# A change to a kernel

A Trainium2 kernel in raw Bass. Each change is traced through the code before it is run; then its result is given, and at the end why.

## The inputs

From the reference program:

~~~python
kernel_name = 'mk_cond_seq_d2_seqx_r8_2ebdb4'
~~~

The reference program's inputs, by name, type and shape:

~~~text
x: float32 [8, 128, 144]
cond_1152: float32 [8, 144]
L0_cond_W_qkv: float32 [144, 432]
L0_cond_b_qkv: float32 [432]
L0_cond_W_proj: float32 [144, 144]
L0_cond_b_proj: float32 [144]
L0_cond_W_fc1: float32 [144, 576]
L0_cond_b_fc1: float32 [576]
L0_cond_W_fc2: float32 [576, 144]
L0_cond_b_fc2: float32 [144]
L0_cond_W_ada: float32 [144, 864]
L0_cond_b_ada: float32 [864]
L1_cond_qkv_w: float32 [144, 432]
L1_cond_qkv_b: float32 [432]
L1_cond_out_w: float32 [144, 144]
L1_cond_out_b: float32 [144]
L1_cond_w1: float32 [144, 576]
L1_cond_b1: float32 [576]
L1_cond_w2: float32 [576, 144]
L1_cond_b2: float32 [144]
L1_cond_ada_w: float32 [144, 864]
L1_cond_ada_b: float32 [864]
~~~

## The kernel

This version passes the check below. Parts that the changes do not touch are left out, as marked.

~~~python
import concourse.bass as bass
from concourse import mybir
from contextlib import ExitStack
def dit_two_blocks(nc, x, cond_t, w_ada, w_qkv, w_proj, w_fc1, w_fc2, marks, out):
    F32 = mybir.dt.float32
    F32R = mybir.dt.float32r
    ALU = mybir.AluOpType
    ACT = mybir.ActivationFunctionType
    AX = mybir.AxisListType
    B, T, C = x.shape
    L = w_qkv.shape[0]
    P = 128
    H = 16
    D = C // H
    R = C - P
    F = w_fc1.shape[2]
    MT = -(-F // P)
    FR = F - (MT - 1) * P
    HP = P // 4
    G = H // 4
    GB = 4
    NG = B // GB
    BANK = 512
    HALF = H * T // 2
    ODD = D + 1
    EPS = 1e-6
    SCALE = 1.0 / 3.0
    ADA = 6 * C
    AC = ADA // 4
    LO_R, HI_R, ONES, LO_A = C, C + R, C + 2 * R, 2 * P
    MAX_HI, MAX_LO = 3 * D, 3 * D + 1
    ctx = ExitStack()
    with ctx:
        def sb(name, shape, dt=F32):
            return ctx.enter_context(nc.sbuf_tensor(name, shape, dt))
        def sem(name):
            return ctx.enter_context(nc.semaphore(name))
        X = sb("X", [P, B, C])
# ... lines 39 to 69 left out
        HS = sb("HS", [P, 2, 3 * P], F32R)
        HT = sb("HT", [P, 3, T], F32R)
        HTM = sb("HTM", [P, NG, 3, GB * T], F32R)
        QK = sb("QK", [P, 3, 2 * (H * HP + 3 * D)], F32R)
        V = sb("V", [P, 4, H * HP])
        KT = sb("KT", [P, 3, G * T], F32R)
# ... lines 76 to 79 left out
        OT = sb("OT", [P, 2 * T])
# ... lines 81 to 86 left out
        GE = sb("GE", [P, NG, MT, GB * T])
        S1 = ctx.enter_context(nc.psum_tensor("S1", [P, 2 * BANK], F32))
        S2 = ctx.enter_context(nc.psum_tensor("S2", [P, 2 * BANK], F32))
        b4, b5, b6, b7 = (ctx.enter_context(nc.psum_tensor(f"bank{i}", [P, BANK], F32)) for i in (4, 5, 6, 7))
# ... lines 91 to 93 left out
        ada_dram = nc.dram_tensor("ada_scratch", (L, HP, ADA), F32, kind="Internal").ap()
# ... lines 95 to 154 left out
        t5_done = sem("t5_done")
        o_evac = sem("o_evac")
        proj_done = sem("proj_done")
        mul_done = sem("mul_done")
        x1_done = sem("x1_done")
        fc1_done = sem("fc1_done")
# ... lines 161 to 164 left out
        def fc2_bank(l, b):
            return b7 if l == L - 1 and b % 2 else b4
        def s1_bank(b, half):
            return S2 if b == 0 and half == 1 else S1
        def heads(ap):
            return ap.rearrange("p (h r) -> p h r", r=HP)
        def plane(n, k):
            return QK[:, n % 3, k * (H * HP + 2 * D):k * (H * HP + 2 * D) + H * HP]
        def both(n, q_at, k_at, columns):
            step = H * HP + 2 * D + k_at - q_at
            pair = QK[:, n % 3, q_at:q_at + 2 * step].rearrange("p (k c) -> p k c", k=2)[:, :, 0:H * HP]
            return pair.rearrange("p k (h r) -> p k h r", r=HP)[:, :, :, 0:columns]
        def by_row(ap):
            return ap.rearrange("p (g j r) -> p j g r", r=HP, g=G)
        FIRST, LAST = -3, B + 1
        def norms(i):
            if i < B - 4:
                return [i + 3]
            return {B - 4: [B - 1, B], B: [i + 4, i + 5], B + 1: [i + 5]}.get(i, [i + 4])
        def split_norms(i):
            return (norms(i), []) if i == B else (norms(i)[0:1], norms(i)[1:])
        FIRST_NORMS = 3
        def k_on_scalar(b):
            return b > GB
        def transposes(i):
            return norms(i - 1) if i > FIRST else []
        block = ctx.enter_context(nc.Block())
        @block.sync
        def _(sp):
            def load(to, frm, s):
                sp.dma_start(to, frm).then_inc(s, 16)
            def load_split(raw, w, l, n, s):
                load(raw[:, 0, 0:n], w[l, 0:P, :], s)
                load(raw[0:w.shape[1] - P, 1, 0:n], w[l, P:, :], s)
            def load_ada(l, half):
                cols = slice(half * 3 * C, (half + 1) * 3 * C)
                load(wada[:, l, 0, cols], w_ada[l, 0:P, cols], wada_in[2 * l + half])
            def store_ada(l):
                sp.wait_ge(ada_ready, l + 1)
                load(ada_dram[l, :, :].rearrange("b (g c) -> g b c", g=4), ada[:, l, :], ada_out[l])
            def load_mods(mod, l, b0, b1, half, s):
                load(mod[:, b0:b1, :],
                     ada_dram[l, b0:b1, half * 3 * C:(half + 1) * 3 * C].partition_broadcast(P), s)
            def load_qkv(l):
                if l > 0:
                    sp.wait_ge(wq_ready, l)
                    sp.wait_ge(wq_rest_ready, 1)
                load_split(raw_q, w_qkv, l, 3 * C, raw_q_in)
            def load_proj(l):
                if l > 0:
                    sp.wait_ge(proj_done, B * l)
                else:
                    sp.wait_ge(wp_cleared, 1)
                load(wp[:, 0, :], w_proj[l, 0:P, :], wp_in)
                load(wp[0:R + 1, 1, :], w_proj[l, P:C + 1, :], wp_in)
            def load_fc1(l):
                if l > 0:
                    sp.wait_ge(w1_ready, l)
                load_split(raw_1, w_fc1, l, F, raw_1_in)
            def load_fc2(l):
                if l > 0:
                    sp.wait_ge(fc2_done, B * l)
                load(w2[:, 0:MT - 1, :], w_fc2[l, 0:(MT - 1) * P, :].rearrange("(m p) c -> p m c", p=P), w2_in)
                load(w2[0:FR + 1, MT - 1, :], w_fc2[l, (MT - 1) * P:F + 1, :], w2_in)
            def load_mod1(l):
                sp.wait_ge(ada_out[l], 16)
                if l > 0:
                    sp.wait_ge(mul_done, B * (l - 1) + GB)
                for k, (b0, b1) in enumerate(((0, 2), (2, 4), (4, B))):
                    if l > 0 and b1 == B:
                        sp.wait_ge(mul_done, B * l)
                    load_mods(MOD1, l, b0, b1, 0, mod1_in[k])
            def load_mod2(l, pair):
                if l > 0 and pair == 0:
                    sp.wait_ge(mul2_done, B * l)
                load_mods(MOD2, l, 2 * pair, 2 * pair + 2, 1, mod2_in[pair])
# ... lines 241 to 277 left out
        def _(pool):
            steps, masks = [0], [0]
            def link(ins):
                steps[0] += 1
                ins.then_inc(pool_step, 1)
                pool.wait_ge(pool_step, steps[0])
            def low_weights(l, part, raw, w, n, hi, ready, first=0, end=None):
                pieces = [slice(c, min(c + P, n)) for c in range(0, n, P)][first:end]
                if part == 0:
                    pool.wait_ge(hi, 2 * l + 1)
                    for c in pieces:
                        last = nc.gpsimd.tensor_scalar(split_lo[:, c], split_hi[:, c].bitcast(F32), low_row, 1.0,
                                                       ALU.mult, ALU.mult)
                    last.then_inc(masked, 1)
                elif part == 1:
                    masks[0] += 1
                    pool.wait_ge(masked, masks[0])
                    for c in pieces:
                        nc.gpsimd.tensor_tensor(w[:, 2, c], raw[:, 1, c], split_lo[:, c], ALU.subtract)
                else:
                    pool.wait_ge(hi, 2 * l + 2)
                    for c in pieces:
                        last = nc.gpsimd.tensor_tensor(w[:, 1, c], raw[:, 0, c], w[:, 0, c].bitcast(F32), ALU.subtract)
                    if end is None:
                        last.then_inc(ready, 1)
            def low_weights_first():
                n = 3 * C
                pool.wait_ge(wq_hi, 1)
                for c in range(0, n, C):
                    last = nc.gpsimd.tensor_tensor(wq[:, 1, c:c + C], raw_q[:, 0, c:c + C], wq[:, 0, c:c + C].bitcast(F32),
                                                   ALU.subtract)
                last.then_inc(wq_ready, 1)
            def inv_std(q):
                pool.wait_ge(stats_done, q + 1)
                link(nc.gpsimd.tensor_scalar(veps[:, q % 2:q % 2 + 1], mv[:, q % 2, 1:2], 1.0, EPS, ALU.mult, ALU.add))
                nc.gpsimd.tensor_tensor(rstd[:, q % 2:q % 2 + 1], veps[:, q % 2:q % 2 + 1], mhalf[:],
                                        ALU.pow).then_inc(rstd_done, 1)
            def modulate(q, l, b):
                k = slice(q % 2, q % 2 + 1)
                pool.wait_ge(rstd_done, q + 1)
                link(nc.gpsimd.tensor_scalar(shift0[:, k], mv[:, q % 2, 0:1], rstd[:, k], -1.0, ALU.mult, ALU.mult))
                link(nc.gpsimd.tensor_scalar(h1[:], X[:, b, :], rstd[:, k], shift0[:, k], ALU.mult, ALU.add))
                pool.wait_ge(mod1_in[min(b // 2, 2)], 16 * (l + 1))
                link(nc.gpsimd.tensor_tensor(h2[:], h1[:], MOD1[:, b, C:2 * C], ALU.mult))
                nc.gpsimd.tensor_tensor(hf[:, q % 2, :], h2[:], MOD1[:, b, 0:C], ALU.add).then_inc(h_ready, 1)
            def low_part(q):
                hs, h = HS[:, q % 2, :], hf[:, q % 2, :]
                pool.wait_ge(hs_hi, q + 1)
                nc.gpsimd.tensor_tensor(hs[:, LO_A:LO_A + P], h[:, 0:P], hs[:, 0:P].bitcast(F32), ALU.subtract)
                nc.gpsimd.tensor_tensor(hs[:, LO_R:LO_R + R], h[:, P:C], hs[:, P:C].bitcast(F32), ALU.subtract)
                nc.gpsimd.tensor_copy(hs[:, HI_R:HI_R + R], hs[:, P:C].bitcast(F32)).then_inc(hs_lo, 1)
            def add_residual(n, b):
                pool.wait_ge(mul_done, n + 1)
                nc.gpsimd.tensor_tensor(X[:, b, :], X[:, b, :], tmp[:, n % 2, :], ALU.add).then_inc(x1_done, 1)
            def slot(l, i):
                q0, n = 2 * B * l, B * l + i
                for q in norms(i):
                    inv_std(q0 + q)
                for q in norms(i):
                    if q < B:
                        modulate(q0 + q, l, q)
                for q in norms(i):
                    low_part(q0 + q)
                if 0 <= i - 2 < B:
                    add_residual(n - 2, i - 2)
                if 6 <= i < 9 and l + 1 < L:
                    low_weights(l + 1, i - 6, raw_q, wq, 3 * C, wq_hi, wq_ready)
                if l == 0 and i == 1:
                    low_weights(0, 2, raw_1, w1[:, 0, :, :], MT * P, w1_hi, w1_ready, 0, 3)
                if l == 0 and i == 2:
                    low_weights(0, 2, raw_1, w1[:, 0, :, :], MT * P, w1_hi, w1_ready, 3)
                if l == 0 and i == 3:
                    nc.gpsimd.memset(GE[:, :, MT - 1, :], 1.0).then_inc(pool_cleared, 1)
            nc.gpsimd.memset(mhalf[:], -0.5).then_inc(mhalf_set, 1)
            for l in range(L):
                nc.gpsimd.memset(wada[:, l, 1, :], 0.0).then_inc(wada_cleared, 1)
            link(nc.gpsimd.memset(V[:], 0.0))
            nc.gpsimd.memset(V[:].rearrange("p a (h r) -> p (a h) r", r=HP)[:, :, D:D + 1], 1.0).then_inc(pool_cleared, 1)
            inv_std(0)
            low_weights_first()
            inv_std(1)
            low_part(1)
            inv_std(2)
            pool.wait_ge(const_in, 16)
            low_weights(0, 0, raw_1, w1[:, 0, :, :], MT * P, w1_hi, w1_ready)
            low_part(2)
            low_weights(0, 1, raw_1, w1[:, 0, :, :], MT * P, w1_hi, w1_ready)
            slot(0, 0)
            for l in range(L):
                for i in range(1 if l == 0 else 0, LAST + 1):
                    slot(l, i)
                inv_std(2 * B * (l + 1) - 1)
                if l + 1 < L:
                    for i in range(FIRST, 0):
                        slot(l + 1, i)
        @block.scalar
        def _(act):
            def high_weights(part, l, raw, w, n, arrived, hi):
                act.wait_ge(arrived, 32 * (l + 1))
                if part == 0:
                    if hi is w1_hi:
                        act.wait_ge(wq_rest_ready, 1)
                        act.wait_ge(masked, 2 * l)
                    else:
                        act.wait_ge(masked, l)
                    nc.scalar.copy(split_hi[:, 0:n], raw[:, 1, 0:n]).then_inc(hi, 1)
                else:
                    nc.scalar.copy(w[:, 0, 0:n], raw[:, 0, 0:n]).then_inc(hi, 1)
            def high_part(q):
                act.wait_ge(h_ready, q + 1)
                if q >= 2:
                    act.wait_ge(t1_done, q - 1)
                nc.scalar.copy(HS[:, q % 2, 0:C], hf[:, q % 2, :]).then_inc(hs_hi, 1)
            def evac_ht(q, n):
                act.wait_ge(t1_done, q + 1)
                if n > 0:
                    act.wait_ge(qkv_done, n)
                nc.scalar.copy(HT[:].rearrange("p k t -> p (k t)"), b5[:, 0:3 * T]).then_inc(ht_evac, 1)
            def split_qkv(n):
                act.wait_ge(qkv_done, n + 1)
                if n >= 3:
                    act.wait_ge(t3_done, n - 2)
                if n >= 4:
                    act.wait_ge(pv_done[1], n - 3)
                src = b5[:, 0:2 * C].rearrange("p (k h d) -> p k h d", d=D, k=2)
                nc.scalar.copy(both(n, 0, D, 2 * D).rearrange("p k h (s d) -> p k h s d", d=D),
                               src.unsqueeze(3).broadcast_to([P, 2, H, 2, D]))
                nc.scalar.copy(heads(V[:, n % 4, :])[:, :, 0:D],
                               b5[:, 2 * C:3 * C].rearrange("p (h d) -> p h d", d=D)).then_inc(split_done, 1)
            def evac_kt(n):
                act.wait_ge(tk_done, n + 1)
                if n >= 3:
                    act.wait_ge(s2_done[1], n - 2)
                nc.scalar.copy(KT[:, n % 3, :], b6[:]).then_inc(kt_evac, 1)
            def evac_q1(n):
                act.wait_ge(tq_done, n + 1)
                if n >= 2:
                    act.wait_ge(s1_done[1], n - 1)
                nc.scalar.copy(Q1T[:, n % 2, :], b7[:]).then_inc(q1_evac, 1)
            def evac_q2(n):
                act.wait_ge(t3_done, n + 1)
                if n > 0:
                    act.wait_ge(s2_done[1], n)
                nc.scalar.copy(Q2T[:], b6[:]).then_inc(q2_evac, 1)
            def exp_half(n, half):
                act.wait_ge(s2_done[half], n + 1)
                if n > 0:
                    act.wait_ge(pv_done[half], n)
                nc.scalar.activation(Pr[:, half * HALF:(half + 1) * HALF], S2[:], ACT.Exp,
                                     scale=SCALE).then_inc(exp_done[half], 1)
            def evac_ot(n):
                act.wait_ge(pv_done[1], n + 1)
                if n > 0:
                    act.wait_ge(t4_done, n)
                nc.scalar.copy(OT[:], b7[:, 0:2 * T]).then_inc(ot_evac, 1)
            def evac_o(n):
                act.wait_ge(t5_done, n + 1)
                if n > 0:
                    act.wait_ge(proj_done, n)
                nc.scalar.copy(oT[:].rearrange("p k t -> p (k t)"), b4[:, 0:2 * T]).then_inc(o_evac, 1)
            def evac_htm(q, n):
                act.wait_ge(t1_done, q + 1)
                gg, g, c = n // GB, n // GB % NG, n % GB * T
                if gg >= NG:
                    act.wait_ge(fc1_done, MT * (gg - 1))
                nc.scalar.copy(HTM[:, g, :, c:c + T],
                               b5[:, 0:3 * T].rearrange("p (k t) -> p k t", k=3)).then_inc(ht_evac, 1)
            def gelu(gg, g, m):
                act.wait_ge(fc1_done, MT * gg + m + 1)
                if gg >= NG:
                    act.wait_ge(fc2_done, GB * (gg - 1))
                if gg == 0 and m == MT - 1:
                    act.wait_ge(pool_cleared, 2)
                rows = P if m < MT - 1 else FR
                nc.scalar.activation(GE[0:rows, g, m, :], fc1_bank[(MT * g + m) % 4][0:rows, :],
                                     ACT.Gelu_apprx_tanh).then_inc(gelu_done, 1)
            def finish_ada(l):
                act.wait_ge(ada_mm, l + 1)
                nc.scalar.copy(ada[:, l, :], ada_bank[l][:, 0:AC]).then_inc(ada_ready, 1)
            def slot(l, i):
                q0, n0 = 2 * B * l, B * l
                if l == 0 and i == 1:
                    exp_half(n0, 0)
                if 0 <= i + 1 < B and k_on_scalar(i + 1):
                    evac_kt(n0 + i + 1)
                for q in transposes(i)[0:1]:
                    if q < B:
                        evac_ht(q0 + q, n0 + q)
                    else:
                        evac_htm(q0 + q, n0 + q - B)
                if i == LAST:
                    nc.scalar.activation(table[:], mhalf[:], ACT.Gelu_apprx_tanh)
                if 0 <= i + 1 < B:
                    evac_q1(n0 + i + 1)
                if l > 0 and i in (-2, -1):
                    high_weights(i + 2, l, raw_1, w1[:, l, :, :], MT * P, raw_1_in, w1_hi)
                if i in (6, 7) and l + 1 < L:
                    if i == 6:
                        act.wait_ge(qkv_done, n0 + B)
                    high_weights(i - 6, l + 1, raw_q, wq, 3 * C, raw_q_in, wq_hi)
                if 0 <= i - 1 < B and (l > 0 or i > 1):
                    exp_half(n0 + i - 1, 0)
                if 0 <= i + 2 < B:
                    split_qkv(n0 + i + 2)
                if 0 <= i - 2 < B:
                    evac_o(n0 + i - 2)
                for q in split_norms(i)[0]:
                    high_part(q0 + q)
                if l > 0 and i == 0:
                    nc.scalar.activation(table[:], mhalf[:], ACT.Exp)
                if 0 <= i - 1 < B:
                    exp_half(n0 + i - 1, 1)
                if 0 <= i < B:
                    evac_q2(n0 + i)
                for q in transposes(i)[1:]:
                    evac_htm(q0 + q, n0 + q - B)
                if 0 <= i - 1 < B:
                    evac_ot(n0 + i - 1)
                for q in split_norms(i)[1]:
                    high_part(q0 + q)
                if i == LAST:
                    for m in range(3):
                        gelu(NG * l, 0, m)
            nc.scalar.dma_start(cT[:, 0, :], cond_t[0:P, :]).then_inc(cond_in, 16)
            act.wait_ge(cleared, 1)
            nc.scalar.dma_start(cT[0:R, 1, :], cond_t[P:C, :]).then_inc(cond_in, 16)
            act.wait_ge(mhalf_set, 1)
            nc.scalar.activation(table[:], mhalf[:], ACT.Exp)
            nc.scalar.dma_start(consts[:], marks).then_inc(const_in, 16)
            act.wait_ge(cond_in, 32)
            nc.scalar.activation(ce[:], cT[:], ACT.Exp, scale=-1.0).then_inc(silu_e, 1)
            for part in (1, 0):
                high_weights(part, 0, raw_q, wq, 3 * C, raw_q_in, wq_hi)
            act.wait_ge(dve_cleared, 1)
            high_part(0)
            finish_ada(0)
            evac_ht(0, 0)
            high_part(1)
            act.wait_ge(pool_cleared, 1)
            split_qkv(0)
            high_weights(0, 0, raw_1, w1[:, 0, :, :], MT * P, raw_1_in, w1_hi)
            evac_q1(0)
            evac_ht(1, 1)
            high_part(2)
            high_weights(1, 0, raw_1, w1[:, 0, :, :], MT * P, raw_1_in, w1_hi)
            split_qkv(1)
            finish_ada(1)
            evac_q1(1)
            evac_ht(2, 2)
            evac_q2(0)
            split_qkv(2)
            high_part(3)
            for l in range(L):
                for i in range(1 if l == 0 else 0, LAST + 1):
                    slot(l, i)
                q0, n0 = 2 * B * l + B, B * l
                gelu(NG * l, 0, 3)
                high_part(q0 + B - 1)
                gelu(NG * l, 0, 4)
                evac_htm(q0 + B - 2, n0 + B - 2)
                evac_htm(q0 + B - 1, n0 + B - 1)
                for m in range(MT):
                    gelu(NG * l + 1, 1, m)
# ... lines 541 to 543 left out
        def _(dve):
            steps = [0]
            def link(ins):
                steps[0] += 1
                ins.then_inc(dve_step, 1)
                dve.wait_ge(dve_step, steps[0])
            def norm_stats(q, b):
                if q >= 2:
                    dve.wait_ge(h_ready, q - 1)
                link(nc.vector.bn_stats(bst[:, q % 2, :], X[:, b, :]))
                nc.vector.bn_aggr(mv[:, q % 2, :], bst[:, q % 2, :]).then_inc(stats_done, 1)
            def scale_mlp(q, l, b):
                dve.wait_ge(stats_done, q + 1)
                dve.wait_ge(mod2_in[b // 2], 16 * (l + 1))
                nc.vector.scalar_tensor_tensor(out=h1m[:, q % 2, :], in0=X[:, b, :], scalar=mv[:, q % 2, 0:1],
                                               in1=MOD2[:, b, C:2 * C],
                                               op0=ALU.subtract, op1=ALU.mult).then_inc(scaled, 1)
            def shift_mlp(q, l, b):
                dve.wait_ge(scaled, B * l + b + 1)
                dve.wait_ge(rstd_done, q + 1)
                dve.wait_ge(h_ready, q)
                dve.wait_ge(hs_lo, q - 1)
                nc.vector.scalar_tensor_tensor(out=hf[:, q % 2, :], in0=h1m[:, q % 2, :], scalar=rstd[:, q % 2:q % 2 + 1],
                                               in1=MOD2[:, b, 0:C],
                                               op0=ALU.mult, op1=ALU.add).then_inc(h_ready, 1)
# ... lines 569 to 581 left out
            def low_part(q):
                hs, h = HS[:, q % 2, :], hf[:, q % 2, :]
                dve.wait_ge(hs_hi, q + 1)
                dve.wait_ge(hs_lo, q)
                nc.vector.tensor_tensor(hs[:, LO_A:LO_A + P], h[:, 0:P], hs[:, 0:P].bitcast(F32), ALU.subtract)
                nc.vector.tensor_tensor(hs[:, LO_R:LO_R + R], h[:, P:C], hs[:, P:C].bitcast(F32), ALU.subtract)
                nc.vector.tensor_copy(hs[:, HI_R:HI_R + R], hs[:, P:C].bitcast(F32)).then_inc(hs_lo, 1)
            def low_weights_first():
                n = 3 * C
                dve.wait_ge(wq_hi, 2)
                nc.vector.scalar_tensor_tensor(out=wq[:, 2, :], in0=split_hi[:, 0:n].bitcast(F32), scalar=neg_low[:],
                                               in1=raw_q[:, 1, :], op0=ALU.mult, op1=ALU.add).then_inc(wq_rest_ready, 1)
            def low_weights(l, part):
                dve.wait_ge(w1_hi, 2 * l + 1 + part)
                if part == 0:
                    nc.vector.scalar_tensor_tensor(out=w1[:, l, 2, :], in0=split_hi[:].bitcast(F32), scalar=neg_low[:],
                                                   in1=raw_1[:, 1, :], op0=ALU.mult, op1=ALU.add)
                else:
                    nc.vector.tensor_tensor(w1[:, l, 1, :], raw_1[:, 0, :], w1[:, l, 0, :].bitcast(F32),
                                            ALU.subtract).then_inc(w1_ready, 1)
            def low_qk(n):
                dve.wait_ge(split_done, n + 1)
                nc.vector.tensor_tensor(both(n, 2 * D, 0, D),
                                        b5[:, 0:2 * C].rearrange("p (k h d) -> p k h d", d=D, k=2),
                                        both(n, D, D, D).bitcast(F32), ALU.subtract).then_inc(lo_done, 1)
            def evac_kt(n):
                dve.wait_ge(tk_done, n + 1)
                if n >= 3:
                    dve.wait_ge(s2_done[1], n - 2)
                nc.vector.tensor_copy(KT[:, n % 3, :], b6[:]).then_inc(kt_evac, 1)
            def neg_max(b, n, half):
                dve.wait_ge(s1_done[half], n + 1)
                if n >= 2:
                    dve.wait_ge(nm_done, n - 1)
                nc.vector.tensor_reduce(nm[:, n % 2, half * H // 2:(half + 1) * H // 2],
                                        s1_bank(b, half)[:].rearrange("p (h t) -> p h t", t=T), AX.X, ALU.max,
                                        negate=True).then_inc(max_done[half], 1)
            def split_max(n):
                v = by_row(plane(n, 0))
                m = nm[:, n % 2, :].rearrange("p (j g) -> p j g", g=G).unsqueeze(3)
                dve.wait_ge(max_done[1], n + 1)
                link(nc.vector.tensor_copy(v[:, :, :, MAX_HI:MAX_HI + 1], m))
                nc.vector.tensor_tensor(v[:, :, :, MAX_LO:MAX_LO + 1], m, v[:, :, :, MAX_HI:MAX_HI + 1].bitcast(F32),
                                        ALU.subtract).then_inc(nm_done, 1)
            def normalise(n):
                v = b4[:, 0:2 * T].rearrange("p (a r) -> p a r", r=HP)[:, :, 0:2 * ODD].rearrange(
                    "p a (k d) -> p a k d", k=2)
                r = rs[:].rearrange("p (a k) -> p a k", k=2).unsqueeze(3)
                dve.wait_ge(t4_done, n + 1)
                link(nc.vector.reciprocal(r, v[:, :, :, D:D + 1]))
                if n > 0:
                    dve.wait_ge(t5_done, n)
                nc.vector.tensor_tensor(o[:, 0:C].rearrange("p (a k d) -> p a k d", d=D, k=2), v[:, :, :, 0:D],
                                        r.broadcast_to([P, H // 2, 2, D]), ALU.mult).then_inc(norm_done, 1)
            def gate(n, b):
                dve.wait_ge(proj_done, n + 1)
                if n >= 2:
                    dve.wait_ge(x1_done, n - 1)
                nc.vector.tensor_tensor(tmp[:, n % 2, :], b4[:, 2 * T:2 * T + C], MOD1[:, b, 2 * C:3 * C],
                                        ALU.mult).then_inc(mul_done, 1)
            def residual2(l, b):
                n = B * l + b
                dve.wait_ge(fc2_done, n + 1)
                nc.vector.tensor_tensor(tmp2[:, n % 2, :], fc2_bank(l, b)[:, 0:C], MOD2[:, b, 2 * C:3 * C],
                                        ALU.mult).then_inc(mul2_done, 1)
                dve.wait_ge(mul2_done, n + 1)
                nc.vector.tensor_tensor(X[:, b, :], X[:, b, :], tmp2[:, n % 2, :], ALU.add).then_inc(x2_done, 1)
            def stats(l, q):
                n = B * l
                if q >= B:
                    dve.wait_ge(x1_done, n + q - B + 1)
                elif l == 0:
                    dve.wait_ge(x_in[0 if q == 0 else 1 if q < FIRST_NORMS else 2], 16)
                else:
                    dve.wait_ge(x2_done, n - B + q + 1)
                norm_stats(2 * B * l + q, q % B)
            def slot(l, i):
                q0, n = 2 * B * l, B * l + i
                if l > 0 and i < 0:
                    residual2(l - 1, i + 4)
                if 0 <= i + 1 < B and not k_on_scalar(i + 1) and (l > 0 or i > 1):
                    evac_kt(n + 1)
                if l > 0 and i == 0:
                    neg_max(i, n, 0)
                if l > 0 and i == 1:
                    residual2(l - 1, GB + 2)
                if 0 <= i - 2 < B:
                    normalise(n - 2)
                if 0 <= i < B and (l > 0 or i > 0):
                    neg_max(i, n, 1)
                    if l == 0 and i == 1:
                        evac_kt(n + 1)
                    split_max(n)
                for q in split_norms(i)[0]:
                    if q >= B:
                        scale_mlp(q0 + q, l, q - B)
                        shift_mlp(q0 + q, l, q - B)
                if l > 0 and i == 0:
                    residual2(l - 1, GB)
                if l == 0 and i == 0:
                    neg_max(1, 1, 0)
                if 0 <= i + 2 < B:
                    low_qk(n + 2)
                if 0 <= i and i + 1 < B and (l > 0 or i > 0):
                    neg_max(i + 1, n + 1, 0)
                if l > 0 and i in (0, 1):
                    residual2(l - 1, GB + 2 * i + 1)
                for q in split_norms(i)[1]:
                    scale_mlp(q0 + q, l, q - B)
                    shift_mlp(q0 + q, l, q - B)
                if 0 <= i - 2 < B:
                    gate(n - 2, i - 2)
                for q in norms(i + 1) if i < LAST else [2 * B - 1]:
                    stats(l, q)
                if l > 0 and i in (-2, -1):
                    low_weights(l, i + 2)
            nc.vector.memset(cT[:, 1, :], 0.0).then_inc(cleared, 1)
            nc.vector.memset(warm[:].bitcast(F32), 0.0).then_inc(warm_ready, 1)
            nc.vector.memset(raw_q[:, 1, :], 0.0).then_inc(cleared, 1)
            nc.vector.memset(cs[:, 0, :], 0.0)
            nc.vector.memset(cs[:, 1, :], 1.0)
            nc.vector.memset(raw_1[:], 0.0).then_inc(cleared, 1)
            nc.vector.memset(wp[:, 1, :], 0.0).then_inc(wp_cleared, 1)
            nc.vector.memset(HS[:, :, ONES + 2:LO_A].bitcast(F32), 0.0)
            nc.vector.memset(HS[:, :, ONES:ONES + 2].bitcast(F32), 1.0)
            for third in range(3):
                for k, fill in ((0, 0.0), (1, 1.0)):
                    last = nc.vector.memset(heads(plane(third, k))[:, :, MAX_HI:HP].bitcast(F32), fill)
            last.then_inc(dve_cleared, 1)
            dve.wait_ge(cond_in, 32)
            dve.wait_ge(silu_e, 1)
            link(nc.vector.tensor_scalar_add(ce[:], ce[:], 1.0))
            link(nc.vector.reciprocal(cr[:], ce[:]))
            for r, k in ((P, 0), (R, 1)):
                last = nc.vector.tensor_tensor(cs[0:r, k, 0:B], cT[0:r, k, :], cr[0:r, k, :], ALU.mult)
            last.then_inc(silu_done, 1)
            stats(0, 0)
            dve.wait_ge(const_in, 16)
            nc.vector.tensor_copy(ident_r[:], ident).then_inc(ident_ready, 1)
            link(nc.vector.tensor_scalar(neg_low[:], low_row, -1.0, None, ALU.mult))
            modulate_first(0)
            low_part(0)
            stats(0, 1)
            low_weights_first()
            modulate_first(1)
            stats(0, 2)
            low_qk(0)
            modulate_first(2)
            evac_kt(0)
            link(nc.vector.memset(o[:], 0.0))
            nc.vector.memset(o[:, C:C + 1], 1.0)
            stats(0, 3)
            neg_max(0, 0, 0)
            neg_max(0, 0, 1)
            low_qk(1)
            split_max(0)
            evac_kt(1)
            for l in range(L):
                for i in range(LAST + 1):
                    slot(l, i)
                scale_mlp(2 * B * (l + 1) - 1, l, B - 1)
                shift_mlp(2 * B * (l + 1) - 1, l, B - 1)
                low_part(2 * B * (l + 1) - 1)
                if l + 1 < L:
                    residual2(l, 0)
                    stats(l + 1, 0)
                    for i in range(FIRST, 0):
                        slot(l + 1, i)
                else:
                    for b in range(B):
                        residual2(l, b)
        @block.tensor
        def _(pe):
            def keep_warm(bank, times):
                for _ in range(times):
                    nc.tensor.matmul(bank[:], warm[:], warm[:].unsqueeze(1).broadcast_to([P, BANK // P, P]),
                                     start=True, stop=True)
            def transpose_h(q):
                pe.wait_ge(hs_lo, q + 1)
                for k in range(3):
                    last = nc.tensor.transpose(b5[:, k * T:(k + 1) * T].bitcast(F32R),
                                               HS[:, q % 2, k * P:(k + 1) * P], ident_r[:])
                last.then_inc(t1_done, 1)
            def qkv(l, b, q, n):
                if b == 0:
                    pe.wait_ge(wq_ready, l + 1)
                    pe.wait_ge(wq_rest_ready, 1)
                pe.wait_ge(ht_evac, q + 1)
                pairs = ((0, 0), (0, 1), (1, 2), (2, 0))
                for k, (h, w) in enumerate(pairs):
                    last = nc.tensor.matmul(b5[:, 0:3 * C], HT[:, h, :], wq[:, w, :], start=(k == 0), stop=(k == 3))
                last.then_inc(qkv_done, 1)
            def transpose_k(l, b, n):
                pe.wait_ge(lo_done, n + 1)
                if b >= 2:
                    pe.wait_ge(q2_evac, n - 1)
                if b == 1:
                    pe.wait_ge(kt_evac, n)
                for g in range(G):
                    last = nc.tensor.transpose(b6[:, g * T:(g + 1) * T].bitcast(F32R),
                                               plane(n, 1)[:, g * P:(g + 1) * P], ident_r[:])
                last.then_inc(tk_done, 1)
            def transpose_q(b, n):
                if b >= 3:
                    pe.wait_ge(ot_evac, n - 2)
                elif b > 0:
                    pe.wait_ge(q1_evac, n)
                elif n == 0:
                    pe.wait_ge(h_ready, 2)
                for g in range(G):
                    last = nc.tensor.transpose(b7[:, g * T:(g + 1) * T].bitcast(F32R),
                                               plane(n, 0)[:, g * P:(g + 1) * P], ident_r[:])
                last.then_inc(tq_done, 1)
            def rows_of(half, k, rows=HP):
                return slice(HP * (2 * half + k), HP * (2 * half + k) + rows)
            def max_scores(b, n, half, g):
                for k in range(2):
                    r, c = rows_of(half, k, 3 * D), slice(g * T, (g + 1) * T)
                    last = nc.tensor.matmul(s1_bank(b, half)[:, k * BANK + g * T:k * BANK + (g + 1) * T],
                                            Q1T[r, n % 2, c], KT[r, n % 3, c], start=True, stop=True)
                if g == G - 1:
                    last.then_inc(s1_done[half], 1)
            def exp_scores(n, half, g):
                for k in range(2):
                    r, c = rows_of(half, k), slice(g * T, (g + 1) * T)
                    last = nc.tensor.matmul(S2[:, k * BANK + g * T:k * BANK + (g + 1) * T], KT[r, n % 3, c], Q2T[r, c],
                                            start=True, stop=True)
                if g == G - 1:
                    last.then_inc(s2_done[half], 1)
            def first_scores(n):
                if n == 0:
                    pe.wait_ge(ada_ready, 1)
                else:
                    pe.wait_ge(gelu_done, MT * NG * (n // B))
                    pe.wait_ge(max_done[1], n)
                pe.wait_ge(kt_evac, n + 1)
                pe.wait_ge(q1_evac, n + 1)
                for g in range(G):
                    for half in range(2):
                        max_scores(0, n, half, g)
            def pair_x(i, n):
                if i == 1:
                    pe.wait_ge(max_done[1], n)
                pe.wait_ge(q2_evac, n)
                if n > 1:
                    pe.wait_ge(exp_done[1], n - 1)
                if i < B:
                    pe.wait_ge(max_done[0], n + 1)
                for g in range(G):
                    exp_scores(n - 1, 0, g)
                    if i < B:
                        max_scores(i, n, 1, g)
            def pair_y(i, n):
                if i > 0:
                    pe.wait_ge(exp_done[0], n)
                if i + 1 < B:
                    pe.wait_ge(kt_evac, n + 2)
                    pe.wait_ge(q1_evac, n + 2)
                    pe.wait_ge(max_done[1 if i > 0 else 0], n + 1)
                for g in range(G):
                    if i > 0:
                        exp_scores(n - 1, 1, g)
                    if i + 1 < B:
                        max_scores(i + 1, n + 1, 0, g)
            def transpose_q2(b, n):
                pe.wait_ge(kt_evac, n + 2 if b + 1 < B else n + 1)
                if b >= B - 2:
                    keep_warm(b6, 1)
                pe.wait_ge(nm_done, n + 1)
                for g in range(G):
                    last = nc.tensor.transpose(b6[:, g * T:(g + 1) * T].bitcast(F32R),
                                               plane(n, 0)[:, g * P:(g + 1) * P], ident_r[:])
                last.then_inc(t3_done, 1)
            def values(b, n, half):
                pe.wait_ge(exp_done[half], n + 1)
                if half == 0:
                    if b + 2 < B:
                        pe.wait_ge(q1_evac, n + 3)
                    elif n > 0:
                        pe.wait_ge(ot_evac, n)
                for k in range(2):
                    for g in range(G):
                        j = 2 * half + k
                        h, p = G * g + j, G * j + g
                        last = nc.tensor.matmul(b7[HP * g:HP * (g + 1), half * T:(half + 1) * T],
                                                V[:, n % 4, HP * h - ODD * k:HP * (h + 1) - ODD * k],
                                                Pr[:, p * T:(p + 1) * T], start=(k == 0), stop=(k == 1))
                last.then_inc(pv_done[half], 1)
            def transpose_ot(l, b, n):
                pe.wait_ge(ot_evac, n + 1)
                if b > 0:
                    pe.wait_ge(mul_done, n)
                elif l > 0:
                    pe.wait_ge(mul2_done, n)
                else:
                    pe.wait_ge(ada_ready, L)
                for half in range(2):
                    by_half = b4[:, 0:2 * T].rearrange("p (g a r) -> p a g r", a=2, r=HP)
                    last = nc.tensor.transpose(by_half[:, half, :, :], OT[:, half * T:(half + 1) * T], ident)
                last.then_inc(t4_done, 1)
            def transpose_o(n):
                pe.wait_ge(norm_done, n + 1)
                for k in range(2):
                    last = nc.tensor.transpose(b4[:, k * T:(k + 1) * T], o[:, k * P:(k + 1) * P], ident)
                last.then_inc(t5_done, 1)
            def project(l, b, n):
                pe.wait_ge(o_evac, n + 1)
                if b == 0:
                    pe.wait_ge(wp_in, 32 * (l + 1))
                for k in range(2):
                    last = nc.tensor.matmul(b4[:, 2 * T:2 * T + C], oT[:, k, :], wp[:, k, :],
                                            start=(k == 0), stop=(k == 1))
                last.then_inc(proj_done, 1)
            def fc1(l, g, m):
                k = MT * g + m
                if m == 0:
                    pe.wait_ge(ht_evac, 2 * B * l + B + GB * (g + 1))
                    pe.wait_ge(w1_ready, l + 1)
                if k >= 4:
                    pe.wait_ge(gelu_done, MT * NG * l + k - 3)
                elif k == 0:
                    pe.wait_ge(max_done[1], B * (l + 1))
                elif k == 2:
                    pe.wait_ge(exp_done[1], B * (l + 1))
                pairs = ((0, 0), (0, 2), (1, 0), (2, 1))
                for s, (w, h) in enumerate(pairs):
                    last = nc.tensor.matmul(fc1_bank[k % 4], w1[:, l, w, m * P:(m + 1) * P], HTM[:, g, h, :],
                                            start=(s == 0), stop=(s == 3))
                last.then_inc(fc1_done, 1)
            def fc2(l, b, n):
                g = b // GB
                if b == 0:
                    pe.wait_ge(w2_in, 32 * (l + 1))
                    pe.wait_ge(mul_done, n + B)
                elif l < L - 1:
                    pe.wait_ge(mul2_done, n)
                elif b >= 2:
                    pe.wait_ge(mul2_done, n - 1)
                c = (b % GB) * T
                for m in range(MT):
                    if b % GB == 0:
                        pe.wait_ge(gelu_done, MT * (NG * l + g) + m + 1)
                    rows = P if m < MT - 1 else FR + 1
                    last = nc.tensor.matmul(fc2_bank(l, b)[:, 0:C], GE[0:rows, g, m, c:c + T], w2[0:rows, m, :],
                                            start=(m == 0), stop=(m == MT - 1))
                last.then_inc(fc2_done, 1)
            def first_mods(b):
                if b == 0:
                    pe.wait_ge(wada_in[0], 16)
                    pe.wait_ge(wada_rest_in[0], 16)
                for k in range(2):
                    last = nc.tensor.matmul(first_mods_bank[b][:, 0:2 * C], cs[:, k, b:b + 1].broadcast_to([P, P]),
                                            wada[:, 0, k, 0:2 * C], start=(k == 0), stop=(k == 1))
                last.then_inc(mods_mm, 1)
            def ada_columns(l):
                for half in range(2):
                    pe.wait_ge(wada_in[2 * l + half], 16)
                pe.wait_ge(wada_rest_in[l], 16)
                for k in range(2):
                    for g in range(4):
                        last = nc.tensor.matmul(ada_bank[l][HP * g:HP * (g + 1), 0:AC], cs[:, k, :],
                                                wada[:, l, k, AC * g:AC * (g + 1)],
                                                start=(k == 0), stop=(k == 1))
                last.then_inc(ada_mm, 1)
            def slot(l, i):
                q0, n = 2 * B * l, B * l + i
                if l == 0 and i == 1:
                    pair_x(i, n)
                if 0 <= i + 1 < B:
                    transpose_k(l, i + 1, n + 1)
                for q in transposes(i)[0:1]:
                    if 1 <= q <= B:
                        pe.wait_ge(lo_done, n - i + q)
                    elif q > 0 or l > 0:
                        pe.wait_ge(ht_evac, q0 + q)
                    transpose_h(q0 + q)
                if 0 <= i + 1 < B:
                    transpose_q(i + 1, n + 1)
                if l > 0 and i in (-2, -1):
                    fc1(l - 1, 1, i + 4)
                if l > 0 and i == 1:
                    fc2(l - 1, GB + 2, n - 1 - B + GB + 2)
                if l > 0 and i == 0:
                    first_scores(n)
                if i <= 0 and 0 <= i + 2 < B:
                    qkv(l, i + 2, q0 + i + 2, n + 2)
                if l > 0 and i == 0:
                    fc2(l - 1, GB, n - B + GB)
                if i == B:
                    pair_x(i, n)
                if i == LAST:
                    fc1(l, 0, 2)
                if 0 <= i - 2 < B:
                    transpose_ot(l, i - 2, n - 2)
                if 0 < i < B and (l > 0 or i > 1):
                    pair_x(i, n)
                if i == B:
                    fc1(l, 0, 0)
                if i > 0 and 0 <= i + 2 < B:
                    qkv(l, i + 2, q0 + i + 2, n + 2)
                if B - 2 <= i < B:
                    pe.wait_ge(ht_evac, q0 + i + 4)
                    keep_warm(b5, 2)
                if 0 <= i - 2 < B:
                    transpose_o(n - 2)
                if 0 <= i <= B:
                    pair_y(i, n)
                if 0 <= i < B:
                    transpose_q2(i, n)
                if l > 0 and i in (0, 1):
                    fc2(l - 1, GB + 2 * i + 1, n - i - B + GB + 2 * i + 1)
                if i >= B:
                    fc1(l, 0, 1 if i == B else 3)
                if 0 <= i - 2 < B:
                    project(l, i - 2, n - 2)
                for q in transposes(i)[1:]:
                    pe.wait_ge(lo_done, n - i + B)
                    pe.wait_ge(ht_evac, q0 + q)
                    transpose_h(q0 + q)
                if 0 <= i - 1 < B:
                    for half in range(2):
                        values(i - 1, n - 1, half)
            pe.wait_ge(warm_ready, 1)
            spare = fc1_bank[3]
            keep_warm(spare, 9)
            pe.wait_ge(silu_done, 1)
            first_mods(0)
            first_mods(1)
            ada_columns(0)
            keep_warm(spare, 1)
            pe.wait_ge(ident_ready, 1)
            transpose_h(0)
            keep_warm(spare, 2)
            qkv(0, 0, 0, 0)
            first_mods(2)
            keep_warm(spare, 2)
            transpose_k(0, 0, 0)
            transpose_q(0, 0)
            transpose_h(1)
            first_scores(0)
            pe.wait_ge(h_ready, 3)
            keep_warm(b4, 1)
            qkv(0, 1, 1, 1)
            ada_columns(1)
            keep_warm(b6, 3)
            transpose_k(0, 1, 1)
            transpose_q(1, 1)
            pe.wait_ge(lo_done, 2)
            transpose_h(2)
            pe.wait_ge(max_done[1], 1)
            keep_warm(spare, 2)
            transpose_q2(0, 0)
            pair_y(0, 0)
            qkv(0, 2, 2, 2)
            pe.wait_ge(ada_ready, L)
            keep_warm(b4, 3)
            for l in range(L):
                for i in range(1 if l == 0 else 0, LAST + 1):
                    slot(l, i)
                q0, n0 = 2 * B * l, B * l
                pe.wait_ge(ht_evac, q0 + 2 * B - 2)
                transpose_h(q0 + 2 * B - 2)
                fc1(l, 0, 4)
                fc2(l, 0, n0)
                pe.wait_ge(ht_evac, q0 + 2 * B - 1)
                transpose_h(q0 + 2 * B - 1)
                fc2(l, 1, n0 + 1)
                fc1(l, 1, 0)
                fc2(l, 2, n0 + 2)
                fc1(l, 1, 1)
                if l + 1 < L:
                    slot(l + 1, -2)
                    fc2(l, 3, n0 + 3)
                    slot(l + 1, -1)
                    fc1(l, 1, 4)
                else:
                    fc2(l, 3, n0 + 3)
                    for m in range(2, MT):
                        fc1(l, 1, m)
            for b in range(GB, B):
                fc2(L - 1, b, B * (L - 1) + b)
def kernel(**inputs):
# ... lines 1064 to 1067 left out
    def by_layer(names, rows):
        return np.stack([np.concatenate(rows(np.asarray(inputs[w]), np.asarray(inputs[b])[None, :])) for w, b in names])
    def plain(w, b):
        return [w, b]
    def stacked(w, b):
        return [w, w[128:], w[128:], b, b]
# ... lines 1074 to 1078 left out
    def with_ones(w, b):
        return [w, b, ones]
# ... lines 1081 to 1096 left out
    aps = {k: nc.dram_tensor(f"in_{k}", a.shape, mb.dt.from_np(a.dtype), kind="ExternalInput").ap()
           for k, a in arrays.items()}
    out = nc.dram_tensor("out_x", x.shape, mb.dt.from_np(x.dtype), kind="ExternalOutput").ap()
# ... lines 1100 to 1103 left out
~~~

## The check

Each version is built for the chip and then run in the instruction-level simulator with its race detector on. The run must end, and the outputs must be finite and agree with the reference within bounds. A version can fail by a data race, a semaphore race, a deadlock, NaN or inf, wrong values, a read of memory that it has not written, or a refusal by the build. The simulator fills memory that was never written with NaN and refuses most reads of bytes that still belong to an earlier tile. The race detector takes semaphore waits and drains, with what follows from them, as order. Queue order serves between TensorE's matmuls and transposes, except in the row-tile case below; on another engine it does not order a compute instruction's write after an earlier compute instruction's read, whatever the distance. It also counts as data races, when nothing orders them, two engines on one PSUM bank and 32-partition quadrant, reads included; two matmuls from different row tiles of one tiling mode into one bank and quadrant; and two Pool instructions in which different Q7 cores both read or both write the same 16 partitions, the cores being counted from each operand's start partition. A wait on an engine's compute instruction covers its earlier compute instructions. Most reads of SBUF or PSUM bytes last written under another tensor's name are refused, padding included.

## Change 1, to the kernel above

~~~diff
--- before.py
+++ after.py
@@ -338,7 +338,9 @@
                         modulate(q0 + q, l, q)
                 for q in norms(i):
                     low_part(q0 + q)
-                if 0 <= i - 2 < B:
+                if 0 <= i - 3 < B - 2:
+                    add_residual(n - 3, i - 3)
+                if i in (B, LAST):
                     add_residual(n - 2, i - 2)
                 if 6 <= i < 9 and l + 1 < L:
                     low_weights(l + 1, i - 6, raw_q, wq, 3 * C, wq_hi, wq_ready)
@@ -469,6 +471,8 @@
                     nc.scalar.activation(table[:], mhalf[:], ACT.Gelu_apprx_tanh)
                 if 0 <= i + 1 < B:
                     evac_q1(n0 + i + 1)
+                if 0 <= i - 3 < B - 2:
+                    evac_o(n0 + i - 3)
                 if l > 0 and i in (-2, -1):
                     high_weights(i + 2, l, raw_1, w1[:, l, :, :], MT * P, raw_1_in, w1_hi)
                 if i in (6, 7) and l + 1 < L:
@@ -479,7 +483,7 @@
                     exp_half(n0 + i - 1, 0)
                 if 0 <= i + 2 < B:
                     split_qkv(n0 + i + 2)
-                if 0 <= i - 2 < B:
+                if i in (B, LAST):
                     evac_o(n0 + i - 2)
                 for q in split_norms(i)[0]:
                     high_part(q0 + q)
@@ -628,6 +632,8 @@
                     "p a (k d) -> p a k d", k=2)
                 r = rs[:].rearrange("p (a k) -> p a k", k=2).unsqueeze(3)
                 dve.wait_ge(t4_done, n + 1)
+                if n > 0:
+                    dve.wait_ge(proj_done, n)
                 link(nc.vector.reciprocal(r, v[:, :, :, D:D + 1]))
                 if n > 0:
                     dve.wait_ge(t5_done, n)
@@ -665,13 +671,17 @@
                     neg_max(i, n, 0)
                 if l > 0 and i == 1:
                     residual2(l - 1, GB + 2)
-                if 0 <= i - 2 < B:
+                if i == LAST:
                     normalise(n - 2)
                 if 0 <= i < B and (l > 0 or i > 0):
                     neg_max(i, n, 1)
                     if l == 0 and i == 1:
                         evac_kt(n + 1)
                     split_max(n)
+                if 0 <= i - 3 < B - 2:
+                    gate(n - 3, i - 3)
+                if 0 <= i - 2 < B - 1:
+                    normalise(n - 2)
                 for q in split_norms(i)[0]:
                     if q >= B:
                         scale_mlp(q0 + q, l, q - B)
@@ -689,7 +699,7 @@
                 for q in split_norms(i)[1]:
                     scale_mlp(q0 + q, l, q - B)
                     shift_mlp(q0 + q, l, q - B)
-                if 0 <= i - 2 < B:
+                if i in (B, LAST):
                     gate(n - 2, i - 2)
                 for q in norms(i + 1) if i < LAST else [2 * B - 1]:
                     stats(l, q)
@@ -870,7 +880,8 @@
             def transpose_ot(l, b, n):
                 pe.wait_ge(ot_evac, n + 1)
                 if b > 0:
-                    pe.wait_ge(mul_done, n)
+                    pe.wait_ge(o_evac, n)
+                    pe.wait_ge(mul_done, n if b == B - 1 else n - 1)
                 elif l > 0:
                     pe.wait_ge(mul2_done, n)
                 else:
@@ -881,6 +892,8 @@
                 last.then_inc(t4_done, 1)
             def transpose_o(n):
                 pe.wait_ge(norm_done, n + 1)
+                if n > 0:
+                    pe.wait_ge(mul_done, n)
                 for k in range(2):
                     last = nc.tensor.transpose(b4[:, k * T:(k + 1) * T], o[:, k * P:(k + 1) * P], ident)
                 last.then_inc(t5_done, 1)
@@ -971,18 +984,20 @@
                     pair_x(i, n)
                 if i == LAST:
                     fc1(l, 0, 2)
+                if 0 < i < B and (l > 0 or i > 1):
+                    pair_x(i, n)
                 if 0 <= i - 2 < B:
                     transpose_ot(l, i - 2, n - 2)
-                if 0 < i < B and (l > 0 or i > 1):
-                    pair_x(i, n)
                 if i == B:
                     fc1(l, 0, 0)
                 if i > 0 and 0 <= i + 2 < B:
                     qkv(l, i + 2, q0 + i + 2, n + 2)
+                if 0 <= i - 3 < B - 2:
+                    project(l, i - 3, n - 3)
                 if B - 2 <= i < B:
                     pe.wait_ge(ht_evac, q0 + i + 4)
                     keep_warm(b5, 2)
-                if 0 <= i - 2 < B:
+                if i in (B, LAST):
                     transpose_o(n - 2)
                 if 0 <= i <= B:
                     pair_y(i, n)
@@ -992,7 +1007,7 @@
                     fc2(l - 1, GB + 2 * i + 1, n - i - B + GB + 2 * i + 1)
                 if i >= B:
                     fc1(l, 0, 1 if i == B else 3)
-                if 0 <= i - 2 < B:
+                if i in (B, LAST):
                     project(l, i - 2, n - 2)
                 for q in transposes(i)[1:]:
                     pe.wait_ge(lo_done, n - i + B)
@@ -1001,6 +1016,8 @@
                 if 0 <= i - 1 < B:
                     for half in range(2):
                         values(i - 1, n - 1, half)
+                if 0 <= i - 2 < B - 2:
+                    transpose_o(n - 2)
             pe.wait_ge(warm_ready, 1)
             spare = fc1_bank[3]
             keep_warm(spare, 9)
~~~

### Trace

1. Hunks in order.
 - Pool `slot`: `add_residual` for images 0..B-3 moves from slot b+2 to b+3; the last two stay at slots B and LAST. Touches X, tmp, mul_done, x1_done.
 - Scalar `slot`, two hunks: `evac_o` moves the same way, placed after `evac_q1`. Touches b4[0:2T], oT, t5_done, o_evac.
 - `normalise`: new wait on proj_done.
 - Vector `slot`, two hunks: `gate` goes to slot b+3 for images 0..B-3; `normalise` moves after `split_max`, except at LAST. Touches b4, tmp, o, rs.
 - `transpose_ot`: waits o_evac n, and mul_done n-1 (n for the last image).
 - `transpose_o`: new wait mul_done n.
 - Tensor `slot`, several hunks: `pair_x` ahead of `transpose_ot`; `project` at slot b+3 before `pair_y`; `transpose_o` at slot end for images 0..B-3; the last two unchanged.

2. The value of B. The `norms` table ends with `B + 1: [i + 5]`, that is q = B+6, and the Vector engine finishes with `[2 * B - 1]`. For the q values to run without a gap, 2B-1 = B+7, so B = 8, LAST = 9. `norms` then gives 0→3, 1→4, 2→5, 3→6, 4→[7, 8], 5→9, 6→10, 7→11, 8→[12, 13], 9→14. That is every q from 3 to 14 once.

3. b4 over the first trips, l = 0. Could the split between slots leave b4 unordered? Tensor slot 2: `pair_x(2)`, `transpose_ot(0)`, ..., then `transpose_o(0)` after norm_done 1. Slot 3: `transpose_ot(1)` waits ot_evac 2, o_evac 1, mul_done 0. It overwrites b4[0:2T], whose last reader is `evac_o(0)`, covered by o_evac 1. `project(0)` follows in TensorE order and also waits o_evac 1. `normalise(1)` reads b4 after t4_done 2 and proj_done 1, so project(0) does not write the bank beside it. `gate(0)` reads after proj_done 1. `transpose_o(1)` waits norm_done 2 and mul_done 1, past both Vector reads. Slot 4: `transpose_ot(2)` waits o_evac 2 and mul_done 1. Every Scalar and Vector read of the bank has a wait on either side here.

4. SBUF operands of the moved code. oT: `evac_o(1)` in Scalar slot 4 waits proj_done 1, and `project(0)` sits in Tensor slot 3. o: `normalise(n)` keeps its wait t5_done n. tmp: `gate(2)` waits x1_done 1, given by Pool slot 3. No new operand shape or engine appears, so the build has nothing new to refuse.

5. Queue order of the early slots. Does Scalar slot 3 stall on `evac_o(0)`? It needs t5_done 1 from the end of Tensor slot 2, behind `values(1)`, which needs exp_done[1] 2 and q1_evac 4; both come from Scalar slot 2. Before it, `evac_q1(4)` needs tq_done 5, issued in Tensor slot 3 before `pair_x`. Does Vector slot 3 stall on `gate(0)`? It needs `project(0)`, behind `pair_x(3)`, `transpose_ot(1)` and `qkv` for image 5; that one needs ht_evac 6 from Scalar slot 3's `evac_ht`. Nothing in that chain waits on a later Vector instruction, `low_qk(5)` included. Slot 3 proceeds.

6. Does x1_done still come in time for `stats`? The lines: `for q in norms(i + 1) if i < LAST else [2 * B - 1]: stats(l, q)` and, for q >= B, `dve.wait_ge(x1_done, n + q - B + 1)`, with n = B*l. For l = 0:
 - Vector slot 3: norms(4) = [7, 8]; q = 8 needs x1_done 1. `gate(0)` is in Vector slot 3, `add_residual` of image 0 in Pool slot 3. Met.
 - Slot 4: q = 9 needs 2; `gate(1)` is in slot 4. Met.
 - Slot 5: q = 10 needs 3; `gate(2)`. Met.
 - Slot 6: q = 11 needs 4; `gate(3)`. Met.
 - Slot 7: norms(8) = [12, 13]. q = 12 needs 5; `gate(4)` is in slot 7, since i-3 = 4. q = 13 needs 6, so image 5 must have been added.

7. Where image 5 is gated. `if 0 <= i - 3 < B - 2: gate(n - 3, i - 3)` gives image 5 at i = 8. `if i in (B, LAST): gate(n - 2, i - 2)` gives images 6 and 7 at i = 8 and 9. Vector slot 7 therefore leaves mul_done at 5. Before the change, `gate(n - 2, i - 2)` at i = 7 was image 5, ahead of `stats` in that same slot.

8. Can anything else raise x1_done to 6? Its only printed increment is in `add_residual`, one per call. The sixth call is image 5 in Pool slot 8, behind `pool.wait_ge(mul_done, n + 1)`, there 6. mul_done comes only from `gate`, and the sixth `gate` lies in Vector slot 8, behind the wait of `stats(0, 13)` on the same in-order queue. The Vector engine waits for x1_done 6, which waits for mul_done 6, which waits for that engine to pass. Pool is stuck even sooner: slot 8 opens with `inv_std(12)` and `inv_std(13)`, and the latter needs stats_done 14, raised only by the blocked `norm_stats`. Buffer depth or timing does not loosen this cycle.

9. Can execution reach that point? Tensor slot 7: the `keep_warm(b5, 2)` wait is ht_evac 11, and q = 10 is evacuated at Scalar slot 7's head, from stats in Vector slot 5. `project(4)` stands before that wait, so `gate(4)` runs and x1_done 5 arrives. Slots 4 to 6 repeat step 3's pattern with counts moved by one. The omitted `modulate_first` runs before slot 0 and has no part in slot 7.

10. Weighing. The bank ordering of b4, the riskiest place for a race, is held by o_evac, proj_done, norm_done and mul_done. The stop in Vector slot 7 of layer 0 is independent of schedule: `stats(0, 13)` waits for an image whose gate is queued behind it. The forecast is a hang in layer 0, before any output is complete.

Verdict before the run: it deadlocks (chance of passing: 3 in 100).

### Result

The version deadlocked.

~~~text
DeadlockException: Deadlock detected!
simulate(): machine quiescent with 17 timeline(s) still parked — deadlock:
  core 0 I-103: parked on SemWait { wait: SyncWait { sync_type: semaphore, id: 180, ant_name: Some("mul_done"), wait_mode: sem_ge_imm, wait_value: Some(8), wait_reg: None }, receive_overhead_ns: 0 }
  core 0 I-1535: parked on SemWait { wait: SyncWait { sync_type: semaphore, id: 181, ant_name: Some("x1_done"), wait_mode: sem_ge_imm, wait_value: Some(6), wait_reg: None }, receive_overhead_ns: 11 }
  core 0 I-2831: parked on SemWait { wait: SyncWait { sync_type: semaphore, id: 176, ant_name: Some("norm_done"), wait_mode: sem_ge_imm, wait_value: Some(7), wait_reg: None }, receive_overhead_ns: 12 }
  core 0 I-338: parked on SemWait { wait: SyncWait { sync_type: semaphore, id: 146, ant_name: Some("stats_done"), wait_mode: sem_ge_imm, wait_value: Some(14), wait_reg: None }, receive_overhead_ns: 35 }
[cut]
~~~

## Trying a fix

Steps 6 to 8 found it: x1_done 6 is `stats(0, 13)`, stats_done 14 Pool's `inv_std(13)`, norm_done 7 `transpose_o(6)`, mul_done 8 likely sync's `load_mod1(1)`; the rest is cut. Image 5 must be gated in slot 7, so its whole chain keeps its former slot.

~~~diff
--- before.py
+++ after.py
@@ -339,7 +339,7 @@
                 for q in norms(i):
                     low_part(q0 + q)
-                if 0 <= i - 3 < B - 2:
+                if 0 <= i - 3 < B - 3:
                     add_residual(n - 3, i - 3)
-                if i in (B, LAST):
+                if i in (B - 1, B, LAST):
                     add_residual(n - 2, i - 2)
                 if 6 <= i < 9 and l + 1 < L:
@@ -472,5 +472,5 @@
                 if 0 <= i + 1 < B:
                     evac_q1(n0 + i + 1)
-                if 0 <= i - 3 < B - 2:
+                if 0 <= i - 3 < B - 3:
                     evac_o(n0 + i - 3)
                 if l > 0 and i in (-2, -1):
@@ -484,5 +484,5 @@
                 if 0 <= i + 2 < B:
                     split_qkv(n0 + i + 2)
-                if i in (B, LAST):
+                if i in (B - 1, B, LAST):
                     evac_o(n0 + i - 2)
                 for q in split_norms(i)[0]:
@@ -679,5 +679,5 @@
                         evac_kt(n + 1)
                     split_max(n)
-                if 0 <= i - 3 < B - 2:
+                if 0 <= i - 3 < B - 3:
                     gate(n - 3, i - 3)
                 if 0 <= i - 2 < B - 1:
@@ -700,5 +700,5 @@
                     scale_mlp(q0 + q, l, q - B)
                     shift_mlp(q0 + q, l, q - B)
-                if i in (B, LAST):
+                if i in (B - 1, B, LAST):
                     gate(n - 2, i - 2)
                 for q in norms(i + 1) if i < LAST else [2 * B - 1]:
@@ -882,5 +882,5 @@
                 if b > 0:
                     pe.wait_ge(o_evac, n)
-                    pe.wait_ge(mul_done, n if b == B - 1 else n - 1)
+                    pe.wait_ge(mul_done, n if b >= B - 2 else n - 1)
                 elif l > 0:
                     pe.wait_ge(mul2_done, n)
@@ -993,10 +993,10 @@
                 if i > 0 and 0 <= i + 2 < B:
                     qkv(l, i + 2, q0 + i + 2, n + 2)
-                if 0 <= i - 3 < B - 2:
+                if 0 <= i - 3 < B - 3:
                     project(l, i - 3, n - 3)
                 if B - 2 <= i < B:
                     pe.wait_ge(ht_evac, q0 + i + 4)
                     keep_warm(b5, 2)
-                if i in (B, LAST):
+                if i in (B - 1, B, LAST):
                     transpose_o(n - 2)
                 if 0 <= i <= B:
@@ -1008,5 +1008,5 @@
                 if i >= B:
                     fc1(l, 0, 1 if i == B else 3)
-                if i in (B, LAST):
+                if i in (B - 1, B, LAST):
                     project(l, i - 2, n - 2)
                 for q in transposes(i)[1:]:
@@ -1017,5 +1017,5 @@
                     for half in range(2):
                         values(i - 1, n - 1, half)
-                if 0 <= i - 2 < B - 2:
+                if 0 <= i - 2 < B - 3:
                     transpose_o(n - 2)
             pe.wait_ge(warm_ready, 1)
~~~

Slot 7 now carries images 4 and 5: `gate(5)` precedes `stats(0, 13)`, and Pool adds image 5 in slot 7. `transpose_o(5)` needs `normalise(5)`, which needs only `pair_x(7)`, `transpose_ot(5)` and `project(4)`, all queued ahead of it. `transpose_ot(6)` now follows `project(5)`, so it waits for mul_done 6. Images 0 to 4 stay delayed. The remaining risk is a race that the hang hid, or a second layer meeting a left-out line. Chance of passing: 85 in 100.

The patched version passed the check.

The pass bears the cycle out, and the patch cures the fault in both layers' slots (not run on a chip). It gives up the later slot for image 5's chain; no hunk was tested alone. Two corrections. "must be gated in slot 7" holds only while `stats(0, 13)` stays there. "needs only" omits `dve.wait_ge(t5_done, n)` in `normalise(5)`, met by `transpose_o(4)`. "likely sync's `load_mod1(1)`" rests on left-out lines.

## Why change 1 failed

A wait that stands in an in-order queue ahead of the only instruction that can lead to its increment never ends. The Trainium skill's PSUM page gives the VectorE and GpSimd queues as strict FIFO; the rest is the code's own waits. Before the change, `gate(n - 2, i - 2)` put image 5's gate ahead of `stats` in Vector slot 7, and Pool slot 7 added the image. A chip would hang too (not run).

The trace in hindsight. The forecast was right, and for the real cause; steps 6 to 8 decided it. The parked wait on norm_done 7, that of `transpose_o(6)` in Tensor slot 8, settles step 9's question whether slot 7 is reached, since Tensor had got past that slot. The remark on the left-out `modulate_first` carried no weight. That no race in b4 came first agrees with step 3, though the hang left the later slots unseen. The patched version ran on to the end with the change's waits on b4 kept, and `transpose_ot(6)` given one count more on mul_done.

To carry over. When per-image work moves one slot later in a software pipeline, recount every wait on its semaphores in each slot, above all where the schedule takes two items at once: here `stats` for norms(8) = [12, 13] needed image 5 a slot before its gate.
